# A change to a kernel

A Trainium2 kernel in raw Bass. Each change is traced through the code before it is run; then its result is given, and at the end why.

## The inputs

From the reference program:

~~~python
kernel_name = 'mk_xattn_ffn_d1_seqx_r4_0881f4'
~~~

The reference program's inputs, by name, type and shape:

~~~text
x: float32 [4, 512, 512]
ctx_512: float32 [4, 512, 128]
L0_xattn_Wq: float32 [128, 128]
L0_xattn_Wk: float32 [128, 128]
L0_xattn_gamma_raw: float32 []
L0_ffn_router_weight: float32 [16, 512]
L0_ffn_router_bias: float32 [16]
L0_ffn_gate_up_proj: float32 [16, 512, 1024]
L0_ffn_gate_up_proj_bias: float32 [16, 1024]
L0_ffn_down_proj: float32 [16, 512, 512]
L0_ffn_down_proj_bias: float32 [16, 512]
~~~

## The kernel

This version passes the check below. Parts that the changes do not touch are left out, as marked.

~~~python
import concourse.bass as bass
from concourse import mybir
from contextlib import ExitStack
P = 128
NB, N, H = 4, 512, 512
C = 128
HEADS = 4
E, TOP_K, D = 16, 4, 512
RT = N // P
NT = NB * RT
TOKENS = NB * N
HC = H // P
# ... lines 13 to 20 left out
AIM = KEEP - 4.5
BIG = 2.0 ** 100
UNROLL = 4
FROZEN = UNROLL
EARLY = NB - 1
TILES = -(-(TOKENS * TOP_K // P + E - 1 + FROZEN) // UNROLL) * UNROLL
SLOTS = E * TOKENS
GU = 2 * D
WIDE = GU + H
TABLE = TILES + 4
LAPS = TILES // UNROLL
SURE = TOKENS * TOP_K // P // UNROLL - 1
# ... lines 33 to 39 stand in the diff
DIRECT = FROZEN + 1
X_UNIT = 2.0 ** 11
def across_dma(T):
    return T - DIRECT + 1
def xattn_moe_kernel(nc, x, ctx_in, wq, wk, gamma_raw, rw, rb, gup, gupb, dwn, dwnb, out):
    f32r = mybir.dt.float32r
    fp32, u32, i32 = mybir.dt.float32, mybir.dt.uint32, mybir.dt.int32
    fp16 = mybir.dt.float16
    ALU = mybir.AluOpType
    ACT = mybir.ActivationFunctionType
    AX = mybir.AxisListType
    x_v = x.rearrange("b (r p) h -> p (b r) h", p=P)
# ... lines 52 to 56 left out
    slot_d = nc.dram_tensor("slot_rows", [SLOTS + P, 2], u32, kind="Internal").ap()
    ctx = ExitStack()
    with ctx:
        def sb(name, shape, dt=fp32):
            return ctx.enter_context(nc.sbuf_tensor(name, shape, dt))
        def sem(name):
            return ctx.enter_context(nc.semaphore(name))
# ... lines 64 to 72 left out
        ps_rw = ps_m[:, 128:128 + HC * E]
# ... lines 74 to 80 left out
        raw_w = sb("raw_w", [P, HC, WIDE])
        bgu = sb("bgu", [P, 3, GU])
        gslot = sb("gslot", [P, UNROLL, 2], u32)
# ... lines 84 to 90 left out
        half_bytes = 2 * HC * WIDE * 4
# ... lines 92 to 102 left out
        w = tile_sb("w", [P, 2, 2, HC, WIDE], f32r)
# ... lines 104 to 106 left out
        xh, xl = tile_sb("xh", [P, 2, H], f32r), tile_sb("xl", [P, 2, H], f32r)
# ... lines 108 to 129 left out
        rwT = sb("rwT", [P, HC * E])
# ... lines 131 to 159 left out
        pads = (SLOTS + P) // P
# ... lines 161 to 163 left out
        xn2 = sb("xn2", [P, RT, N])
# ... lines 165 to 173 left out
        ek = sb("ek", [P, RT, TOP_K])
        dl = sb("dl", [P, RT, TOP_K])
        ex = sb("ex", [P, RT, TOP_K])
        ex_n = sb("ex_n", [P, RT, TOP_K])
        den = sb("den", [P, RT])
        score = sb("score", [P, RT, TOP_K])
        hot = sb("hot", [P, RT, TOP_K, E])
        hotv = sb("hotv", [P, RT, TOP_K, E])
        onehot = sb("onehot", [P, RT, E])
        before = sb("before", [P, NT + 1, E])
        dense = sb("dense", [P, RT, E])
        dense_s = sb("dense_s", [P, RT, BD_ROWS])
# ... lines 186 to 203 stand in the diff
                     "a_done", "at_ps", "x1_done", "var1", "sd1", "aff1", "base_done", "var2", "sd2", "aff2",
# ... lines 205 to 211 stand in the diff
        x_in = [sem(f"x_in{b}") for b in range(NB)]
# ... lines 213 to 218 stand in the diff
            if known(T, FROZEN) and row == 0:
                return 0
            cell = tile_tab[0:1, row, T:T + 1] if isinstance(T, int) else tile_tab[0:1, row, bass.ds(T, 1)]
            return eng.value_load(cell, min_val=0, max_val=(1 << 24) - 1)
        def field(eng, value, name):
            at_bit, bits, most = FIELDS[name]
            if isinstance(value, int):
                return (value >> at_bit) & ((1 << bits) - 1)
            return nc.s_assert_within(eng.snap((value >> at_bit) & ((1 << bits) - 1)), 0, most,
                                      skip_runtime_bounds_check_because="the table is built within these bounds")
        def final_lap(eng):
# ... lines 230 to 235 stand in the diff
        @block.sync
        def _(sp):
            sp.dma_start(wq_sb[:], wq).then_inc(S["const_in"], 16)
            sp.dma_start(wk_sb[:], wk).then_inc(S["const_in"], 16)
            sp.dma_start(ctx_sb[:, 0:RT, :], ctx_v[:, 0:RT, :]).then_inc(S["ctx_in_s"], 16)
            sp.dma_start(rw_sb[:], rw).then_inc(S["const_in"], 16)
            sp.dma_start(rb_sb[:], rb.rearrange("(a e) -> a e", a=1).broadcast_to([P, E])).then_inc(S["const_in"], 16)
            sp.dma_start(gam[:, 0:1], gamma_raw.rearrange("(a e) -> a e", a=1).broadcast_to([P, 1])).then_inc(S["const_in"], 16)
            sp.dma_start(ctx_sb[:, RT:NT, :], ctx_v[:, RT:NT, :]).then_inc(S["ctx_rest_in"], 16)
            for b in range(NB):
                sp.dma_start(x_sb[:, b * RT:(b + 1) * RT, :], x_v[:, b * RT:(b + 1) * RT, :]).then_inc(x_in[b], 16)
            sp.wait_ge(S["zeroed"], 2)
            for row in (0, 32, 64):
                sp.dma_start(bd_raw[row:row + E, :], dwnb).then_inc(S["bd_in"], 16)
            sp.wait_ge(S["dve_c"], 3)
            sp.dma_start(slot_d.rearrange("(p a) t -> p a t", p=P), pad_rows.bitcast(u32)).then_inc(S["pad_out"], 16)
            sp.dma_start(xn_d[TOKENS:TOKENS + P, :], zero_rows).then_inc(S["pad_out"], 16)
            sp.dma_start(xn_d[EARLY * N:TOKENS, :].rearrange("(r p) h -> p r h", p=P),
                         zero_rows.unsqueeze(1).broadcast_to([P, RT, H])).then_inc(S["pad_out"], 16)
            def load_half(e, h, bias_at, trio=0, j=0):
# ... lines 256 to 258 left out
                done, at = S[f"raw_in{h}"], RAW[h] * (e if isinstance(e, int) else j)
                for c in range(HALF * h, HALF * (h + 1)):
                    if c % HALF:
                        if not isinstance(e, int):
                            sp.wait_ge(done, 3 * RAW[h] * trio + at)
                        elif e:
                            sp.wait_ge(done, at)
                    sp.dma_start(raw_w[:, c, 0:GU], gate_up[:, c, :]).then_inc(done, 16)
                    sp.dma_start(raw_w[:, c, GU:WIDE], down[:, c, :]).then_inc(done, 16)
                    at += 32
                    if c == 0:
                        sp.dma_start(bgu[:, bias_at, :], bias.broadcast_to([P, GU])).then_inc(done, 16)
# ... lines 271 to 273 left out
            for b in range(NB):
                rows = slice(b * N, (b + 1) * N)
                if b == EARLY:
                    sp.wait_ge(S["scat"], 16 * RT * TOP_K * EARLY)
                    for k in range(FROZEN):
                        sp.dma_start(gslot[:, k, :], slot_d[k * P:(k + 1) * P, :]).then_inc(gslot_in[k], 16)
                        sp.dma_start(aslot[:, k, :], slot_d[k * P:(k + 1) * P, :]).then_inc(aslot_in[k], 16)
                sp.wait_ge(S["xn2_done"], RT * (b + 1))
                sp.dma_start(xn_d[rows, :].rearrange("(r p) h -> p r h", p=P), xn2[:]).then_inc(S["xn2_out"], 16)
                if b == EARLY:
                    sp.wait_ge(gathered[0], 16)
                    for h in range(2):
                        sp.wait_ge(S["lo_done"], HALF * (h + 1))
                        load_half(1, h, 1)
                sp.wait_ge(S["bo_done"], RT * (b + 1))
                sp.dma_start(out_v[rows, :].rearrange("(r p) h -> p r h", p=P), x_sb[:, b * RT:(b + 1) * RT, :]).then_inc(S["acc_out"], 16)
            sp.wait_ge(S["words_done"], 1)
            for row in range(2):
# ... lines 292 to 301 stand in the diff
                    sp.wait_ge(S["lo_done"], HC * (e - 1) + HALF * (h + 1))
                    load_half(e, h, e % 3)
            with sp.Fori(1, (E - 1) // 3) as trio:
                for j in range(1, 4):
                    for h in range(2):
                        sp.wait_ge(S["lo_done"], HC * 3 * trio + (HC * (j - 1) + HALF * (h + 1)))
                        load_half(3 * trio + j, h, j % 3, trio, j)
            sp.wait_ge(S["all_added"], 1)
        @block.gpsimd
        def _(pool):
            c = S["pool_c"]
            pool.memset(ident[:], 0.0).then_inc(c, 1)
            pool.memset(lower[:], 1.0).then_inc(c, 1)
            pool.memset(ones[:], 1.0).then_inc(c, 1)
            pool.wait_ge(c, 3)
            pool.affine_select(out=ident[:], in_=ident[:], compare_op=ALU.not_equal, fill=1.0, base=0,
                               pattern=[[-1, P]], channel_multiplier=1).then_inc(c, 1)
            pool.affine_select(out=lower[:], in_=lower[:], compare_op=ALU.is_gt, fill=0.0, base=0,
                               pattern=[[1, P]], channel_multiplier=-1).then_inc(c, 1)
            kw = dict(allow_small_or_imprecise_dtypes=True)
            pool.iota(iota_e[:], pattern=[[1, E]], base=0, channel_multiplier=0, **kw).then_inc(c, 1)
# ... lines 323 to 329 stand in the diff
            pool.memset(bd_raw[:], 0.0).then_inc(S["zeroed"], 1)
            pool.memset(dense_s[:], 0.0).then_inc(S["zeroed"], 1)
            n = [0]
            def link(ins):
                n[0] += 1
                ins.then_inc(S["pchain"], 1)
                pool.wait_ge(S["pchain"], n[0])
            scattered = [0]
            def scatter(batches, count):
                for k in range(scattered[0], min(scattered[0] + count, batches * RT * TOP_K)):
                    if k == 0:
# ... lines 341 to 352 left out
            for b in range(NB):
                for it, gain in enumerate(GAINS):
                    for h in range(2):
                        rr = slice(2 * h, 2 * h + 2)
                        pool.wait_ge(S["counted"], RT * (PASSES * b + it) + 2 * h + 2)
                        link(pool.tensor_scalar(step_u[:, h, 0:2], signs[:, b % 2, rr], float(N - 2 * AIM),
# ... lines 359 to 365 left out
            pool.wait_ge(S["xn2_out"], 16 * EARLY)
            pool.wait_ge(S["ctxT_ps"], NB)
            def gather(T, k):
                pool.wait_ge(gslot_in[k], slot_count(T, k))
                if not known(T, UNROLL):
                    if direct(T - UNROLL):
                        pool.wait_ge(S["xT_ps"], T - UNROLL + 1)
                    else:
                        pool.wait_ge(S["x16_low"], across_dma(T - UNROLL))
                pool.sem_inc(S["turn"], 1)
                pool.indirect_dma_start(xg[:, k, :], None, xn_d,
                                        bass.IndirectOffsetOnAxis(gslot[:, k, 0:1], 0)).then_inc(gathered[k], 16)
# ... lines 378 to 384 stand in the diff
                pool.wait_ge(S["y_done"], T + 1)
                if not known(T):
                    pool.wait_ge(S["added"], 16 * T)
                pool.sem_inc(S["turn"], 1)
                pool.indirect_dma_start(out_v, bass.IndirectOffsetOnAxis(aslot[:, k, 0:1], 0),
# ... lines 390 to 397 stand in the diff
                gather(T, T)
# ... lines 399 to 408 stand in the diff
            for T in range(FROZEN, UNROLL * SURE):
                step(T, T % UNROLL)
            with pool.Fori(SURE, final + 1) as lap:
                for k in range(UNROLL):
                    step(UNROLL * lap + k, k)
# ... lines 414 to 424 stand in the diff
            n = [0]
            def link(ins):
                n[0] += 1
                ins.then_inc(S["achain"], 1)
                act.wait_ge(S["achain"], n[0])
            act.wait_ge(S["const_in"], 80)
            nc.scalar.activation(gam[:, 1:2], gam[:, 0:1], ACT.Sigmoid).then_inc(S["gam_done"], 1)
            def ctx_copy(b):
                act.wait_ge(S["ctxT_ps"], b + 1)
                if b:
                    act.wait_ge(S["k_ps"], b)
# ... lines 436 to 485 left out
            def norm(b):
                act.wait_ge(S["aff2"], b + 1)
                if b:
                    act.wait_ge(S["xn2_out"], 16 * b)
                for r in range(RT):
                    nc.scalar.activation(xn2[:, r, :], x_sb[:, RT * b + r, :], ACT.Identity,
# ... lines 492 to 501 left out
            def beside_search(b, it):
# ... lines 503 to 511 left out
                if b >= 2:
# ... lines 513 to 516 left out
                    if it == 5 and b + 1 < NB:
# ... lines 518 to 525 left out
            for b in range(NB):
                if b + 1 < NB:
# ... lines 528 to 532 left out
                if b + 2 < NB:
                    deviations(b + 2)
                if b + 1 < NB:
                    gates(b + 1)
                norm(b)
                if b == NB - 2:
                    exponentials(b)
                    for c in range(HC):
                        act.wait_ge(S[f"raw_in{c // HALF}"], RAW[c // HALF])
                        nc.scalar.copy(w[:, 0, 0, c, :], raw_w[:, c, :]).then_inc(S["hi_done"], 1)
                    routed(b)
            def load_slots(tile, k, buf, done):
                act.dma_start(buf[:, k, :], slot_d[bass.ds(tile * P, P), :]).then_inc(done[k], 16)
            def high_x(T, k):
# ... lines 547 to 567 stand in the diff
                    act.wait_ge(S["y_ps"], T)
                nc.scalar.copy(hh[:, k % 2, :], ps_h[:]).then_inc(S["hh_done"], 1)
            def sigmoid(T, k):
                act.wait_ge(S["gc_done"], T + 1)
                if not known(T):
                    act.wait_ge(S["h_done"], T)
                nc.scalar.activation(sg[:], gc[:], ACT.Sigmoid, scale=ALPHA).then_inc(S["sg_done"], 1)
            def scale_y(T, k):
                act.wait_ge(aslot_in[k], slot_count(T, k))
                act.wait_ge(S["y_ps"], T + 2)
                if not known(T, 2):
                    act.wait_ge(S["added"], 16 * (T - 1))
                nc.scalar.mul(yb[:, k % 2, :], ps_y[k % 2][:],
                              aslot[:, k, 1:2].bitcast(fp32)).then_inc(S["y_done"], 1)
            def split_first(h):
                act.wait_ge(S[f"raw_in{h}"], 2 * RAW[h])
                act.wait_ge(S["acc_out"], 16 * NB)
                for c in range(HALF * h, HALF * (h + 1)):
                    nc.scalar.copy(w[:, 1, 0, c, :], raw_w[:, c, :]).then_inc(S["hi_done"], 1)
            def split_high(own, when):
                for h in range(2):
                    with act.If(field(act, own, f"{when}_{h}")):
                        buf = 1 - field(act, own, "buffer")
                        act.wait_ge(S[f"raw_in{h}"], RAW[h] * field(act, own, "expert") + 2 * RAW[h])
                        act.wait_ge(S["y_ps"], field(act, own, "start") + 1)
                        for c in range(HALF * h, HALF * (h + 1)):
                            nc.scalar.copy(w[:, bass.ds(buf, 1), 0, c, :].rearrange("p a d -> p (a d)"),
                                           raw_w[:, c, :]).then_inc(S["hi_done"], 1)
            def step(T, k):
# ... lines 597 to 610 stand in the diff
                if not known(T, FROZEN):
                    split_high(own, "late")
                elif T >= FROZEN - 2:
                    split_first(T - (FROZEN - 2))
                if not known(T, 3):
                    act.wait_ge(S["added"], 16 * (T - 2))
                if known(T, FROZEN) and T == FROZEN - 1:
                    act.wait_ge(S["table_in"], 32)
                    offs = word(act, 1, T)
                if not known(T, FROZEN - 1):
                    load_slots(field(act, offs, "slots_1"), (k + 1) % UNROLL, aslot, aslot_in)
            high_x(0, 0)
            exponentials(EARLY)
            routed(EARLY)
            for T in range(FROZEN):
                step(T, T)
            act.wait_ge(S["table_done"], 1)
            final = final_lap(act)
            for T in range(FROZEN, UNROLL * SURE):
                step(T, T % UNROLL)
            with act.Fori(SURE, final + 1) as lap:
                for k in range(UNROLL):
                    step(UNROLL * lap + k, k)
            high_h(UNROLL * final + (UNROLL - 1), UNROLL - 1)
            scale_y(UNROLL * final + (UNROLL - 1), UNROLL - 1)
        @block.tensor
        def _(pe):
# ... lines 638 to 642 left out
            for c in range(HC):
# ... lines 644 to 669 left out
            def router_products(b, r):
                pe.wait_ge(S["xt_done"], RT * b + r + 1)
                for c in range(HC):
                    last = nc.tensor.matmul(ps_logit[:, r * E:(r + 1) * E], xn2T[:, r, c * P:(c + 1) * P],
                                            rwT[:, c * E:(c + 1) * E], start=(c == 0), stop=(c == HC - 1))
# ... lines 675 to 694 left out
            def bias_rows(b):
                pe.wait_ge(S["scT_done"], b + 1)
                pe.wait_ge(S["s_done"], RT * min(b + 3, NB))
# ... lines 698 to 705 left out
            for c in range(HC):
                last = nc.tensor.matmul(ps_rw[:, 0:E], ones[:], rwT[:, c * E:(c + 1) * E], start=(c == 0), stop=(c == HC - 1))
# ... lines 708 to 712 left out
            for b in range(NB):
# ... lines 714 to 730 left out
                for r in range(RT):
# ... lines 732 to 735 left out
                    for c in range(HC):
# ... lines 737 to 744 left out
                if b + 1 < NB:
# ... lines 746 to 750 left out
            def tr_x(T, k):
                pe.wait_ge(gathered[k], slot_count(T, k))
                if not known(T):
                    pe.wait_ge(S["xl_done"], T)
                for c in range(HC):
                    last = T_(ps_x[:, c * P:(c + 1) * P], xg[:, k, c * P:(c + 1) * P], ident[:])
                last.then_inc(S["xT_ps"], 1)
            def tr_h(T, k):
                pe.wait_ge(S["h_done"], T + 1)
                if not known(T):
                    pe.wait_ge(S["hl_done"], T)
                for c in range(HC):
                    last = T_(ps_h[:, c * P:(c + 1) * P], hb[:, k % 2, c * P:(c + 1) * P], ident[:])
                last.then_inc(S["hT_ps"], 1)
            def product(out_ps, high, low, buf, cols):
                n_mm = 3 * HC
                m = 0
                for c in range(HC):
# ... lines 769 to 775 left out
            def gate_up(T, k, half, buf):
                cols = slice(half * 512, (half + 1) * 512)
                last = product(psG[k % 2][:, cols], xh[:, k % 2, :], xl[:, k % 2, :], buf, cols)
                if half:
                    last.then_inc(S["gu_ps"], 1)
            def down(T, k, buf):
                pe.wait_ge(S["hl_done"], T + 1)
                if not known(T, 2):
                    pe.wait_ge(S["y_done"], T - 1)
                product(ps_y[k % 2][:], hh[:, k % 2, :], hl[:, k % 2, :], buf, slice(GU, WIDE)).then_inc(S["y_ps"], 1)
            def step(T, k):
                own = word(pe, 0, T)
                buf, need = field(pe, own, "buffer"), HC * field(pe, own, "expert") + HC
                pe.wait_ge(S["lo_done"], need)
                if not direct(T):
                    pe.wait_ge(S["xh_done"], T + 1)
                pe.wait_ge(S["xl_done"], T + 1)
                if not known(T, 2):
                    pe.wait_ge(S["gu_read"], T - 1)
                gate_up(T, k, 0, buf)
                if known(T):
# ... lines 797 to 799 left out
                if direct(T + 1):
                    tr_x(T + 1, (k + 1) % UNROLL)
                if known(T):
                    bias_rows(EARLY)
                if known(T, 2) and T == 1:
                    pe.wait_ge(S["bo_done"], NT)
                gate_up(T, k, 1, buf)
                if not known(T):
                    down(T - 1, (k - 1) % UNROLL, field(pe, own, "buffer_before"))
            tr_x(0, 0)
            rank(EARLY)
            for T in range(FROZEN):
# ... lines 812 to 814 left out
            final = final_lap(pe)
            for T in range(FROZEN, UNROLL * SURE):
                step(T, T % UNROLL)
            with pe.Fori(SURE, final + 1) as lap:
                for k in range(UNROLL):
                    step(UNROLL * lap + k, k)
            last_tile = UNROLL * final + (UNROLL - 1)
            buf = field(pe, word(pe, 0, last_tile), "buffer")
# ... lines 823 to 825 left out
        def _(dve):
            n = [0]
            V = nc.vector
            def link(ins):
                n[0] += 1
                ins.then_inc(S["chain"], 1)
                dve.wait_ge(S["chain"], n[0])
# ... lines 833 to 847 left out
            V.tensor_copy(payload[:, :, 0].rearrange("p (i k) -> p i k", k=TOP_K),
                          token_id[:].bitcast(u32).unsqueeze(2).broadcast_to([P, NT, TOP_K])).then_inc(S["dve_c"], 1)
# ... lines 850 to 882 left out
            def thresholds(b):
# ... lines 884 to 895 left out
                link(V.tensor_scalar(above[:], above[:], 1.0 / BIG, float(KEEP - 1), ALU.mult, ALU.add))
                link(V.scalar_tensor_tensor(out=above[:], in0=tied[:], scalar=float(N), in1=above[:], op0=ALU.mult, op1=ALU.add))
                link(V.tensor_tensor(pick[:], iota8[:].unsqueeze(1).broadcast_to([P, RT, 8]),
                                     above[:].unsqueeze(2).broadcast_to([P, RT, 8]), ALU.is_equal))
# ... lines 900 to 903 left out
            def settle(b):
                dve.wait_ge(S["ok_ps"], b + 1)
                link(V.tensor_reduce(okf[:], ps_ok, AX.X, ALU.add))
                link(V.tensor_scalar(oki[:], okf[:], float(P * RT), None, ALU.is_lt))
# ... lines 908 to 916 left out
                            dve.drain()
                        V.max(top8[:, r, :], work[:, 0, :])
                        dve.drain()
                        V.tensor_copy(thr[:, r:r + 1], top8[:, r, (KEEP - 1) % 8:(KEEP - 1) % 8 + 1])
                        dve.drain()
            def add_bias(b, r):
                dve.wait_ge(S["xn2_done"], RT * b + r + 1)
                dve.wait_ge(S["bd_ps"], RT * b + r + 1)
                V.tensor_tensor(x_sb[:, RT * b + r, :], ps_bias[b][r], x_sb[:, RT * b + r, :], ALU.add).then_inc(S["bo_done"], 1)
            def low_x(T, k):
                if direct(T):
                    dve.wait_ge(S["xh_done"], T + 1)
# ... lines 929 to 937 stand in the diff
                V.scalar_tensor_tensor(out=x16[:, k % 2, H:2 * H], in0=xg[:, k, :], scalar=X_UNIT,
                                       in1=x16[:, k % 2, 0:H], op0=ALU.mult, op1=ALU.subtract).then_inc(S["x16_low"], 1)
            def low_h(T, k):
                dve.wait_ge(S["hh_done"], T + 1)
                V.tensor_tensor(hl[:, k % 2, :], ps_h[:], hh[:, k % 2, :].bitcast(fp32),
                                ALU.subtract).then_inc(S["hl_done"], 1)
            def gate(T, k, bias):
                dve.wait_ge(S["gu_ps"], T + 1)
                V.tensor_tensor(gu[:], psG[k % 2][:], bgu[:, bass.ds(bias, 1), :].rearrange("p a d -> p (a d)"),
                                ALU.add).then_inc(S["gu_read"], 1)
                dve.wait_ge(S["gu_read"], T + 1)
                gv = gu[:].rearrange("p (d t) -> p t d", t=2)
                V.tensor_scalar(gc[:], gv[:, 0, :], LIMIT, None, ALU.min).then_inc(S["gc_done"], 1)
                V.tensor_scalar(uc[:], gv[:, 1, :], LIMIT, -LIMIT, ALU.min, ALU.max).then_inc(S["gated"], 1)
                dve.wait_ge(S["gated"], 2 * T + 1)
                dve.wait_ge(S["gc_done"], T + 1)
# ... lines 954 to 956 left out
                dve.wait_ge(S["sg_done"], T + 1)
                if not known(T, 2):
                    dve.wait_ge(S["hT_ps"], T - 1)
                V.tensor_tensor(hb[:, k % 2, :], h1[:], sg[:], ALU.mult).then_inc(S["h_done"], 1)
            def split_first(h):
                for c in range(HALF * h, HALF * (h + 1)):
                    dve.wait_ge(S["hi_done"], HC + c + 1)
                    V.tensor_tensor(w[:, 1, 1, c, :], raw_w[:, c, :], w[:, 1, 0, c, :].bitcast(fp32),
                                    ALU.subtract).then_inc(S["lo_done"], 1)
            def split_low(own):
                for h in range(2):
                    early, late = FIELDS[f"early_{h}"][0], FIELDS[f"late_{h}"][0]
                    with dve.If(dve.snap(((own >> early) & 1) + ((own >> late) & 1))):
                        buf = dve.snap(1 - field(dve, own, "buffer"), min_val=0, max_val=1)
                        need = HC * field(dve, own, "expert") + HC
                        for c in range(HALF * h, HALF * (h + 1)):
                            dve.wait_ge(S["hi_done"], need + (c + 1))
                            V.tensor_tensor(w[:, bass.ds(buf, 1), 1, c, :].rearrange("p a d -> p (a d)"), raw_w[:, c, :],
                                            w[:, bass.ds(buf, 1), 0, c, :].rearrange("p a d -> p (a d)").bitcast(fp32),
                                            ALU.subtract).then_inc(S["lo_done"], 1)
            def step(T, k):
                own = word(dve, 0, T)
# ... lines 979 to 986 stand in the diff
                elif T >= FROZEN - 2:
                    split_first(T - (FROZEN - 2))
            x_statistics(0)
            sim_statistics(0)
            first_guess(0)
            dve.wait_ge(S["ctxT_ps"], 2)
            V.tensor_copy(ctxT[:], ps_q[:]).then_inc(S["ctxT_done"], 1)
            dve.wait_ge(S["q_ps"], 2)
            V.tensor_copy(qT[:], ps_q[:]).then_inc(S["qk_done"], 1)
            dve.wait_ge(S["k_ps"], 2)
            V.tensor_copy(kT[:], ps_k[:]).then_inc(S["qk_done"], 1)
# ... lines 998 to 1007 left out
            for b in range(NB):
                dve.wait_ge(S["sig_done"], RT * (b + 1))
                for r in range(RT):
                    V.scalar_tensor_tensor(out=A[:, r, :], in0=sim[:, b % 2, r, :], scalar=thr[:, r:r + 1],
                                           in1=A[:, r, :], op0=ALU.is_ge, op1=ALU.mult).then_inc(S["a_done"], 1)
# ... lines 1013 to 1034 left out
                if b + 2 < NB:
                    x_statistics(b + 2)
                if b == EARLY:
                    for c in range(HC):
                        dve.wait_ge(S["hi_done"], c + 1)
                        V.tensor_tensor(w[:, 0, 1, c, :], raw_w[:, c, :], w[:, 0, 0, c, :].bitcast(fp32),
                                        ALU.subtract).then_inc(S["lo_done"], 1)
                if b + 2 < NB:
                    sim_statistics(b + 2)
                if b + 1 < NB:
                    thresholds(b + 1)
                if b + 2 < NB:
# ... lines 1047 to 1066 left out
                V.tensor_tensor(dl[:], best[:, :, 0:TOP_K], best[:, :, 0:1].broadcast_to([P, RT, TOP_K]),
# ... lines 1068 to 1070 left out
                link(V.tensor_tensor(hot[:].rearrange("p r k e -> p (r k) e"),
                                     iota_e[:].unsqueeze(1).broadcast_to([P, RT * TOP_K, E]),
                                     ek[:].rearrange("p r k -> p (r k)").unsqueeze(2).broadcast_to([P, RT * TOP_K, E]),
# ... lines 1074 to 1088 left out
                link(V.tensor_tensor(score[:], ex[:], den[:].unsqueeze(2).broadcast_to([P, RT, TOP_K]), ALU.mult))
                dve.wait_ge(S["rank_ps"], b + 1)
                link(V.tensor_tensor(pos[:], ps_rank.rearrange("p (r e) -> p r e", e=E),
                                     slot0_e[:].unsqueeze(1).broadcast_to([P, RT, E]), ALU.add))
                link(V.tensor_tensor(hotv[:], hot[:], pos[:].unsqueeze(2).broadcast_to([P, RT, TOP_K, E]), ALU.mult))
# ... lines 1094 to 1096 left out
                if b == EARLY - 1:
                    link(V.tensor_scalar(short[:], ps_cnt[:, 0:1], -1.0, float(FROZEN * P), ALU.mult, ALU.add))
                    link(V.tensor_scalar(short[:], short[:], 0.0, None, ALU.max))
                V.tensor_copy(payload[:, sl, 1].bitcast(fp32), score[:].rearrange("p r k -> p (r k)")).then_inc(S["payload_done"], 1)
                link(V.tensor_tensor(hotv[:].rearrange("p r k e -> p (r k) e"), hot[:].rearrange("p r k e -> p (r k) e"),
                                     score[:].rearrange("p r k -> p (r k)").unsqueeze(2).broadcast_to([P, RT * TOP_K, E]),
# ... lines 1103 to 1105 left out
                if b + 1 < NB:
# ... lines 1107 to 1109 left out
                V.tensor_copy(dense_s[:, :, 0:64].rearrange("p r (t e) -> p r t e", t=2)[:, :, :, 0:E].bitcast(f32r),
                              dense[:].unsqueeze(2).broadcast_to([P, RT, 2, E])).then_inc(S["dense_high"], 1)
                dve.wait_ge(S["dense_high"], b + 1)
                V.tensor_tensor(dense_s[:, :, 64:64 + E], dense[:], dense_s[:, :, 0:E], ALU.subtract).then_inc(S["dense_split"], 1)
                if b == EARLY - 1:
                    send(V.tensor_tensor(slot0_e[:, 0:1], slot0_e[:, 0:1], short[:], ALU.add))
                    link(V.tensor_tensor(fill[:, 0:1], fill[:, 0:1], short[:], ALU.add))
            dve.wait_ge(S["rank_ps"], NB)
            V.tensor_tensor(til_i[:], ps_cnt, fill[:], ALU.add).then_inc(S["cnt_read"], 1)
            dve.wait_ge(S["cnt_read"], 1)
            link(V.tensor_scalar(til_i[:], til_i[:], 7, None, ALU.arith_shift_right))
            link(V.tensor_scalar(til[:], til_i[:], 1.0, None, ALU.max))
            link(V.tensor_tensor_scan(cum[:], ones[:, 0:E], til[:], 0.0, ALU.mult, ALU.add))
            send(V.tensor_scalar(room[:], til[:], -1.0, float(TOKENS // P), ALU.mult, ALU.add))
# ... lines 1124 to 1136 stand in the diff
                link(V.tensor_tensor(held[:, 0:2, :], past[:, 0:2, :], turns[:], ALU.mult))
                send(V.tensor_reduce(flag[:, 0:1], held[:, 0:2, :], AX.XY, ALU.add))
                send(V.tensor_tensor(block_at[:], block_at[:], near[:], ALU.add))
                link(V.tensor_tensor(move[:], which[:, 1:5], which[:, 0:4], ALU.subtract))
                nth, splits, stays, second = flag[:, 1:2], flag[:, 2:3], flag[:, 3:4], flag[:, 4:5]
                last, last_1, last_2 = move[:, 1:2], move[:, 2:3], move[:, 3:4]
                send(V.scalar_tensor_tensor(out=nth, in0=which[:, 1:2], scalar=-float(TOKENS // P), in1=block_at[:, 1:2],
                                            op0=ALU.mult, op1=ALU.add))
                send(V.tensor_tensor(splits, last, last_1, ALU.max))
                link(V.tensor_scalar(stays, last, -1.0, 1.0, ALU.mult, ALU.add))
                send(V.scalar_tensor_tensor(out=splits, in0=splits, scalar=3.0, in1=last_2, op0=ALU.mult, op1=ALU.max))
                send(V.scalar_tensor_tensor(out=second, in0=last_1, scalar=1.0, in1=stays, op0=ALU.add, op1=ALU.mult))
                link(V.tensor_scalar(block_at[:], block_at[:], float(SLOTS // P), None, ALU.min))
# ... lines 1150 to 1156 stand in the diff
                link(V.scalar_tensor_tensor(out=splits, in0=which[:, 1:2], scalar=float(E - 1), in1=splits,
                                            op0=ALU.is_lt, op1=ALU.mult))
                V.scalar_tensor_tensor(out=words[:, 0:1], in0=splits, scalar=float(1 << FIELDS["early_0"][0]),
                                       in1=flag[:, 0:1], op0=ALU.mult, op1=ALU.add).then_inc(S["words_done"], 1)
                V.tensor_scalar(laps_tab[:], total_i[0:1, :], 2, None, ALU.arith_shift_right).then_inc(S["table_done"], 1)
            table_words()
            step(1, 1)
            step(2, 2)
            step(3, 3)
            dve.wait_ge(S["table_in"], 32)
            dve.wait_ge(S["table_done"], 1)
            final = final_lap(dve)
            for T in range(FROZEN, UNROLL * SURE):
                step(T, T % UNROLL)
            with dve.Fori(SURE, final + 1) as lap:
                for k in range(UNROLL):
                    step(UNROLL * lap + k, k)
            low_h(UNROLL * final + (UNROLL - 1), UNROLL - 1)
# ... lines 1175 to 1195 left out
~~~

## The check

Each version is built for the chip and then run in the instruction-level simulator with its race detector on. The run must end, and the outputs must be finite and agree with the reference within bounds. A version can fail by a data race, a semaphore race, a deadlock, NaN or inf, wrong values, a read of memory that it has not written, or a refusal by the build. The simulator fills memory that was never written with NaN and refuses most reads of bytes that still belong to an earlier tile. The race detector takes semaphore waits and drains, with what follows from them, as order. Queue order serves between TensorE's matmuls and transposes, except in the row-tile case below; on another engine it does not order a compute instruction's write after an earlier compute instruction's read, whatever the distance. It also counts as data races, when nothing orders them, two engines on one PSUM bank and 32-partition quadrant, reads included; two matmuls from different row tiles of one tiling mode into one bank and quadrant; and two Pool instructions in which different Q7 cores both read or both write the same 16 partitions, the cores being counted from each operand's start partition. A wait on an engine's compute instruction covers its earlier compute instructions. Most reads of SBUF or PSUM bytes last written under another tensor's name are refused, padding included.

## Change 1, to the kernel above

~~~diff
--- before.py
+++ after.py
@@ -33,7 +33,7 @@
 FIELDS = {"expert": (0, 4, E - 1), "buffer": (0, 1, 1), "early_0": (4, 1, 1), "early_1": (5, 1, 1),
           "late_0": (6, 1, 1), "late_1": (7, 1, 1), "start": (8, 7, TILES), "bias": (15, 2, 2),
           "buffer_before": (17, 1, 1),
-          "slots_1": (0, 9, SLOTS // P), "slots_4": (9, 9, SLOTS // P)}
+          "slots_1": (0, 9, SLOTS // P), "slots_5": (9, 9, SLOTS // P)}
 HALF = HC // 2
 BD_ROWS = 64 + E
 RAW = (32 * HALF + 16, 32 * HALF)
@@ -186,18 +186,18 @@
         denseT = sb("denseT", [BD_ROWS, RT * P], f32r)
         pos = sb("pos", [P, RT, E])
         posk = sb("posk", [P, RT, TOP_K])
-        near = sb("near", [P, 6])
+        near = sb("near", [P, 7])
         turns = sb("turns", [P, 2, E])
         til_i = sb("til_i", [P, E], i32)
         til, cum, room = sb("til", [P, E]), sb("cum", [P, E]), sb("room", [P, E])
         spare = hotv[:].rearrange("p r k e -> p (r k e)")
-        past, held = (spare[:, i * 6 * E:(i + 1) * 6 * E].rearrange("p (t e) -> p t e", e=E) for i in range(2))
-        which, block_at = sb("which", [P, 6]), sb("block_at", [P, 6])
+        past, held = (spare[:, i * 7 * E:(i + 1) * 7 * E].rearrange("p (t e) -> p t e", e=E) for i in range(2))
+        which, block_at = sb("which", [P, 7]), sb("block_at", [P, 7])
         move, flag = sb("move", [P, 4]), sb("flag", [P, 8])
         total_i = sb("total_i", [P, 1], i32)
         words = sb("words", [P, 2], i32)
         x16 = sb("x16", [P, 2, 2 * H], fp16)
-        xT16 = sb("xT16", [P, 2, 2 * HC, P], fp16)
+        xT16 = xn2[:].rearrange("p r n -> p (r n)").bitcast(fp16).rearrange("p (k c t) -> p k c t", k=UNROLL, t=P)
         S = {}
         for name in ("const_in", "ctx_in_s", "ctx_rest_in", "pad_out", "pool_c", "dve_c", "rsum_ps", "zeroed", "bd_in", "bd_high", "bd_split", "dense_high", "dense_split", "wT_ps", "wT_done", "gam_done",
                      "ctxT_ps", "ctxT_done", "q_ps", "k_ps", "qk_done", "s_ps", "s_done", "sig_done",
@@ -205,7 +205,7 @@
                      "xn2_done", "xn2_out", "xt_ps", "xt_done", "logit_ps", "dl_done", "ex_done", "hot_done",
                      "rank_ps", "dense_done", "scT_ps", "scT_done", "bd_ps", "bo_done", "acc_out", "slots_done",
                      "payload_done", "scat", "chain", "words_done", "cnt_read", "table_in", "table_done", "guess_done", "counted", "moved", "ok_done", "ok_ps",
-                     "raw_in0", "raw_in1", "hi_done", "lo_done", "xT_ps", "x16_high", "x16_low", "x16_across", "xh_done", "xl_done", "gu_ps", "gu_read", "gc_done", "sg_done",
+                     "raw_in0", "raw_in1", "hi_done", "lo_done", "xT_ps", "x16_high", "x16_low", "xh_done", "xl_done", "gu_ps", "gu_read", "gc_done", "sg_done",
                      "h_done", "hT_ps", "hh_done", "hl_done", "y_ps", "y_done", "added",
                      "gated", "all_added", "achain", "pchain", "turn"):
             S[name] = sem(name)
@@ -213,6 +213,7 @@
         gslot_in = [sem(f"gslot_in{k}") for k in range(UNROLL)]
         aslot_in = [sem(f"aslot_in{k}") for k in range(UNROLL)]
         gathered = [sem(f"gathered{k}") for k in range(UNROLL)]
+        turned = [sem(f"turned{k}") for k in range(UNROLL)]
         def known(T, below=1):
             return isinstance(T, int) and T < below
         def word(eng, row, T):
@@ -230,6 +231,9 @@
             return eng.value_load(laps_tab[0:1, 0:1], min_val=SURE, max_val=LAPS - 1)
         def direct(T):
             return known(T, DIRECT)
+        def turn_count(T, k):
+            done = slot_count(T, k) - 16
+            return done if k else done - 16
         def slot_count(T, k):
             return 16 * ((T - k) // UNROLL + 1) if isinstance(T, int) else 4 * (T - k) + 16
         block = ctx.enter_context(nc.Block())
@@ -292,10 +296,10 @@
                 sp.dma_start(tile_tab[0:1, row, :], words[0:TABLE, row:row + 1]).then_inc(S["table_in"], 16)
             sp.wait_ge(S["table_in"], 32)
             sp.wait_ge(S["scat"], 16 * RT * TOP_K * NB)
-            for T in range(UNROLL):
-                k = T
-                sp.wait_ge(gathered[k], 16)
-                tile = field(sp, word(sp, 1, T), "slots_4")
+            for T in range(FROZEN, FROZEN + UNROLL + 1):
+                k = T % UNROLL
+                sp.wait_ge(gathered[k], 16 * (T // UNROLL))
+                tile = field(sp, word(sp, 1, T - 1), "slots_1") if T == FROZEN else field(sp, word(sp, 1, T - 5), "slots_5")
                 sp.dma_start(gslot[:, k, :], slot_d[bass.ds(tile * P, P), :]).then_inc(gslot_in[k], 16)
             for e in range(2, min(4, E)):
                 for h in range(2):
@@ -323,7 +327,7 @@
             pool.iota(slot0_e[:], pattern=[[TOKENS, E]], base=0, channel_multiplier=0, **kw).then_inc(c, 1)
             pool.iota(token_id[:], pattern=[[P, NT]], base=0, channel_multiplier=1).then_inc(c, 1)
             pool.iota(pad_i, pattern=[[1, (SLOTS + P) // P]], base=0, channel_multiplier=1).then_inc(c, 1)
-            pool.iota(near[:], pattern=[[1, 6]], base=-1, channel_multiplier=1, **kw).then_inc(c, 1)
+            pool.iota(near[:], pattern=[[1, 7]], base=-1, channel_multiplier=1, **kw).then_inc(c, 1)
             pool.memset(fill[:], float(P - 1)).then_inc(c, 1)
             pool.memset(turns[:], 0.0).then_inc(c, 1)
             pool.iota(iota8[:], pattern=[[1, 8]], base=0, channel_multiplier=0, **kw).then_inc(c, 1)
@@ -378,7 +382,7 @@
             def upper_x(T, k):
                 pool.wait_ge(gathered[k], slot_count(T, k))
                 if not direct(T - 2):
-                    pool.wait_ge(S["x16_across"], 16 * across_dma(T - 2))
+                    pool.wait_ge(turned[(k - 2) % UNROLL], turn_count(T - 2, (k - 2) % UNROLL))
                 pool.sem_inc(S["turn"], 1)
                 pool.tensor_scalar(x16[:, k % 2, 0:H], xg[:, k, :], X_UNIT, None, ALU.mult).then_inc(S["x16_high"], 1)
             def add(T, k):
@@ -390,8 +394,8 @@
                                         yb[:, k % 2, :], None, bounds_check=TOKENS - 1, oob_is_err=False,
                                         compute_op=ALU.add).then_inc(S["added"], 16)
             def step(T, k):
-                gather(T + 3, (k + 3) % UNROLL)
-                upper_x(T + 2, (k + 2) % UNROLL)
+                gather(T + 4, k)
+                upper_x(T + 3, (k + 3) % UNROLL)
                 if not known(T):
                     add(T - 1, (k - 1) % UNROLL)
             for T in range(FROZEN):
@@ -399,10 +403,11 @@
             scatter(NB, NT * TOP_K)
             pool.wait_ge(S["xn2_out"], 16 * NB)
             pool.wait_ge(S["acc_out"], 16 * NB)
+            gather(FROZEN, 0)
             for T in range(1, FROZEN):
-                gather(T + 3, (T + 3) % UNROLL)
-                if not direct(T + 2):
-                    upper_x(T + 2, (T + 2) % UNROLL)
+                gather(T + 4, T)
+                if not direct(T + 3):
+                    upper_x(T + 3, (T + 3) % UNROLL)
                 add(T - 1, T - 1)
             pool.wait_ge(S["table_done"], 1)
             final = final_lap(pool)
@@ -414,11 +419,14 @@
             add(UNROLL * final + (UNROLL - 1), UNROLL - 1)
             pool.wait_ge(S["added"], 16 * UNROLL * final + 16 * UNROLL)
             pool.sem_inc(S["all_added"], 1)
-            for k in range(3):
+            for k in range(UNROLL):
                 pool.wait_ge(gathered[k], 16 * final + 32)
             pool.wait_ge(aslot_in[0], 16 * final + 32)
-            pool.wait_ge(gslot_in[3], 16 * final + 32)
-            pool.wait_ge(S["x16_across"], 64 * final + 16 * across_dma(UNROLL + 1))
+            pool.wait_ge(gslot_in[0], 16 * final + 48)
+            pool.wait_ge(turned[0], 16 * final)
+            pool.wait_ge(turned[1], 16 * final + 16)
+            pool.wait_ge(turned[2], 16 * final + 16)
+            pool.wait_ge(turned[3], 16 * final)
             pool.sem_inc(S["turn"], 1)
         @block.scalar
         def _(act):
@@ -547,21 +555,23 @@
                 if direct(T):
                     act.wait_ge(S["xT_ps"], T + 1)
                 else:
-                    act.wait_ge(S["x16_across"], 16 * across_dma(T))
+                    act.wait_ge(turned[k], turn_count(T, k))
                 if not known(T, 2):
                     act.wait_ge(S["gu_ps"], T - 1)
                 if direct(T):
                     nc.scalar.copy(xh[:, k % 2, :], ps_x[:]).then_inc(S["xh_done"], 1)
                 else:
-                    nc.scalar.mul(xh[:, k % 2, :], xT16[:, k % 2, 0:HC, :].rearrange("p c t -> p (c t)"),
+                    nc.scalar.mul(xh[:, k % 2, :], xT16[:, k, 0:HC, :].rearrange("p c t -> p (c t)"),
                                   1.0 / X_UNIT).then_inc(S["xh_done"], 1)
             def turn_x(T, k):
                 act.wait_ge(S["x16_low"], across_dma(T))
-                if not direct(T - 2):
-                    act.wait_ge(S["xh_done"], T - 1)
-                    act.wait_ge(S["xl_done"], T - 1)
+                if known(T, DIRECT + 1):
+                    act.wait_ge(S["xn2_out"], 16 * NB)
+                if not direct(T - UNROLL):
+                    act.wait_ge(S["xh_done"], T - 3)
+                    act.wait_ge(S["xl_done"], T - 3)
                 act.sem_inc(S["turn"], 1)
-                act.dma_start_transpose(xT16[:, k % 2, :, :], x16[:, k % 2, :]).then_inc(S["x16_across"], 16)
+                act.dma_start_transpose(xT16[:, k, :, :], x16[:, k % 2, :]).then_inc(turned[k], 16)
             def high_h(T, k):
                 act.wait_ge(S["hT_ps"], T + 1)
                 if not known(T, 2):
@@ -597,14 +607,14 @@
                 offs = 0
                 if not known(T, FROZEN):
                     own, offs = word(act, 0, T), word(act, 1, T)
-                    load_slots(field(act, offs, "slots_4"), k, gslot, gslot_in)
+                    load_slots(field(act, offs, "slots_5"), (k + 1) % UNROLL, gslot, gslot_in)
                 if not known(T):
                     high_h(T - 1, (k - 1) % UNROLL)
                 high_x(T + 1, (k + 1) % UNROLL)
                 if not known(T, FROZEN):
                     split_high(own, "early")
-                if not direct(T + 2):
-                    turn_x(T + 2, (k + 2) % UNROLL)
+                if not direct(T + 3):
+                    turn_x(T + 3, (k + 3) % UNROLL)
                 sigmoid(T, k)
                 if not known(T):
                     scale_y(T - 1, (k - 1) % UNROLL)
@@ -929,9 +939,9 @@
                     V.tensor_tensor(xl[:, k % 2, :], ps_x[:], xh[:, k % 2, :].bitcast(fp32),
                                     ALU.subtract).then_inc(S["xl_done"], 1)
                 else:
-                    dve.wait_ge(S["x16_across"], 16 * across_dma(T))
+                    dve.wait_ge(turned[k], turn_count(T, k))
                     dve.wait_ge(S["gu_ps"], T - 1)
-                    V.tensor_scalar(xl[:, k % 2, :], xT16[:, k % 2, HC:2 * HC, :].rearrange("p c t -> p (c t)"),
+                    V.tensor_scalar(xl[:, k % 2, :], xT16[:, k, HC:2 * HC, :].rearrange("p c t -> p (c t)"),
                                     1.0 / X_UNIT, None, ALU.mult).then_inc(S["xl_done"], 1)
             def lower_x(T, k):
                 dve.wait_ge(S["x16_high"], across_dma(T))
@@ -979,8 +989,8 @@
                 if not known(T):
                     low_h(T - 1, (k - 1) % UNROLL)
                 low_x(T + 1, (k + 1) % UNROLL)
-                if not direct(T + 2):
-                    lower_x(T + 2, (k + 2) % UNROLL)
+                if not direct(T + 3):
+                    lower_x(T + 3, (k + 3) % UNROLL)
                 gate(T, k, field(dve, own, "bias"))
                 if not known(T, FROZEN):
                     split_low(own)
@@ -1124,13 +1134,13 @@
             send(V.scalar_tensor_tensor(out=turns[:, 1, :], in0=til[:], scalar=float(1 << FIELDS["start"][0]),
                                         in1=turns[:, 1, :], op0=ALU.mult, op1=ALU.add))
             send(V.tensor_scalar(total_i[:], cum[:, E - 1:E], -1.0, None, ALU.add))
-            link(V.tensor_tensor(past, near[:].unsqueeze(2).broadcast_to([P, 6, E]),
-                                 cum[:].unsqueeze(1).broadcast_to([P, 6, E]), ALU.is_ge))
+            link(V.tensor_tensor(past, near[:].unsqueeze(2).broadcast_to([P, 7, E]),
+                                 cum[:].unsqueeze(1).broadcast_to([P, 7, E]), ALU.is_ge))
             low_x(1, 1)
             for r in range(RT):
                 add_bias(EARLY, r)
             send(V.tensor_reduce(which[:], past, AX.X, ALU.add))
-            link(V.tensor_tensor(held, past, room[:].unsqueeze(1).broadcast_to([P, 6, E]), ALU.mult))
+            link(V.tensor_tensor(held, past, room[:].unsqueeze(1).broadcast_to([P, 7, E]), ALU.mult))
             send(V.tensor_reduce(block_at[:], held, AX.X, ALU.add))
             gate(0, 0, 0)
             def table_words():
@@ -1150,7 +1160,7 @@
                 send(V.scalar_tensor_tensor(out=splits, in0=nth, scalar=0.0, in1=splits, op0=ALU.is_equal, op1=ALU.mult))
                 send(V.scalar_tensor_tensor(out=second, in0=nth, scalar=1.0, in1=second, op0=ALU.is_equal, op1=ALU.mult))
                 send(V.scalar_tensor_tensor(out=stays, in0=nth, scalar=2.0, in1=stays, op0=ALU.is_equal, op1=ALU.mult))
-                link(V.scalar_tensor_tensor(out=words[:, 1:2], in0=block_at[:, 5:6], scalar=float(1 << FIELDS["slots_4"][0]),
+                link(V.scalar_tensor_tensor(out=words[:, 1:2], in0=block_at[:, 6:7], scalar=float(1 << FIELDS["slots_5"][0]),
                                             in1=block_at[:, 2:3], op0=ALU.mult, op1=ALU.add))
                 link(V.scalar_tensor_tensor(out=second, in0=stays, scalar=2.0, in1=second, op0=ALU.mult, op1=ALU.add))
                 link(V.scalar_tensor_tensor(out=splits, in0=splits, scalar=4.0, in1=second, op0=ALU.mult, op1=ALU.add))
~~~

### Trace

1. Inventory, in diff order.
- FIELDS: `slots_4` becomes `slots_5`, with the same bits 9..17.
- `near`, `which`, `block_at` go from 6 to 7 columns; `past`/`held` become 7*E slices of `hotv`.
- `xT16` stops being its own tensor of two buffers and becomes a view of `xn2` with four.
- `x16_across` goes; `turned[0..3]` and `turn_count` come.
- SP: loads `gslot` for tiles 4..8, formerly 4..7.
- Pool: `near` iota 7 wide; `upper_x` waits on `turned`; gather runs 4 ahead, upper_x 3 ahead; an extra `gather(FROZEN, 0)`; new tail waits.
- Act: `high_x`, `turn_x` and `load_slots` follow. DVE: `low_x`, `lower_x` and the table follow.

2. Shapes. `xn2` is [P, 4, 512] fp32, 8192 bytes, so 4096 fp16; with k=4 and t=128, c is 8 = 2*HC, which matches the old [2*HC, P] per buffer. `hotv` holds 4*4*16 = 256 elements; 2*7*16 = 224 fits. `slots_5` is capped at SLOTS//P = 256, which fits 9 bits; 256*512+256 is exact in fp32. SBUF use shrinks by about 4 KiB.

3. Table columns. `near` starts at -1, so column 2 is T+1 and column 6 is T+5. The word takes `block_at[:, 6:7]` and `block_at[:, 2:3]`, as the names say. A tile past the total has `block_at` at least 256 and is capped by the `min` line.

4. `turn_count`. Transposes start at tile 5. T=5, k=1: slot_count 32, minus 16 gives 16, the first increment. T=6 and T=7 also give 16. T=8, k=0: 48-16-16 = 16, also the first on `turned[0]`. T=9 gives 32. The symbolic form 4*(T-k)+16 continues identically. Every index agrees.

5. Does the view over `xn2` race with old users? Act's `norm` writes it, SP's store reads it. `turn_x(5)`, the first transpose, carries `act.wait_ge(S["xn2_out"], 16 * NB)`; that covers all four stores and the norms they waited on (`xn2_done`). Act has gone through `exponentials(EARLY)` and `routed(EARLY)`; their waits are left out. However, `turn_x` itself waits `x16_low`, which rests on Pool's `upper_x(5)`, after Pool's full scatter and `acc_out`. The scattered positions and payloads derive from the logits. The bytes read later were written by the transposes under the same name.

6. Reuse of `xT16[k]`. Tile T overwrites T-4. `turn_x(9)` waits xh_done >= 6 and xl_done >= 6, that is tile 5's reads on both engines. `turn_x(5..8)` skip these, since T-4 is direct and used no slot. Correct.

7. `x16` has still two buffers. `upper_x(7)` waits `turned[1] >= 16`, the transpose of tile 5. DVE's read for tile 5 came before that transpose through `x16_low`. `lower_x(7)` follows `x16_high` 3, so its write into the other half inherits the order.

8. First trips on Pool, is there a cycle? After gathers 0..3, scatter and acc_out, `gather(4,0)` needs gslot_in[0] >= 32 and xT_ps >= 1. SP's T=4 load needs gathered[0] >= 16 and the table; DVE runs `table_words()` before `step(1, 1)`. T=1: gather(5), then add(0), which needs y_done 1 from act step 1. T=2: gather(6) needs xT_ps 3, `tr_x(2)` in PE step 1; upper_x(5); add(1). Act step 2 blocks in turn_x(5) on x16_low 1, from DVE step 2, from Pool T=2 before its add(1). So no circle: add(0) needed only act step 1. T=3: gather(7), upper_x(6) after add(1), whose y_done 2 comes in act step 2 after turn_x(5). Act step 3's turn_x(6) then proceeds.

9. Step 4. gather(8,0) needs gslot_in[0] >= 48: frozen, SP T=4, SP T=8. SP's T=8 waits gathered[0] >= 32, gather(4), already issued. It also needs xT_ps 5, `tr_x(4)` in PE step 3. upper_x(7) needs turned[1] 16, started in act step 2. The SP loop sits before `load_half` of expert 2 but waits on no add, so weight loading is not caught in it.

10. Middle trip T: Pool gathers T+4, whose slots act loaded in step T-1, and waits x16_low for tile T, done in DVE step T-3. upper_x(T+3) needs turned of T+1, act step T-2. Act's turn_x(T+3) needs Pool step T up to upper_x, behind add(T-2), y_done from act step T-1. Every dependence points to work ahead in its queue.

11. Does act overwrite `gslot[(k+1) % 4]` while gather(T+1) still reads it? In step T-1 act's turn_x(T+2) waited x16_low, resting on upper_x(T+2); Pool had before that passed `gathered` for T+1 in upper_x(T+1). At T=4, the load of tile 9 into slot 1 follows gather(5) by the same chain, and gslot_in[1] had 32 already, so SP and act increments cannot meet one wait together.

12. `xg[k]` reuse: gather(T+4) waits x16_low T-4, DVE's read of tile T, itself after Pool's read through x16_high. gather(4..8) wait xT_ps 1..5, PE's reads. Closed for both kinds of tile.

13. Could a late DMA increment satisfy an older wait on `turned[k]`? Act's own, DVE's (xl_done) and Pool's wait for T-4 (in upper_x(T-2), earlier than x16_high of T) all precede turn_x(T). Similarly SP's waits on gathered precede the loads that the next gather needs.

14. Transposes still issue from act alone, so no second transposing stream appears; the Trainium skill's DMA page warns only of two streams, or remote writes, together.

15. Tail, last tile 4f+3. Gathers reach 4f+7: each slot f+2 times, 16f+32. gslot loads reach 4f+8: slot 0 has f+3, 16f+48. Transposes reach 4f+6: slot 0 from 8 to 4f+4 is f, slots 1 and 2 are f+1, slot 3 from 7 to 4f+3 is f. All four constants match.

16. Left-out lines might name `x16_across` or `slots_4`; every printed use is replaced, and nothing printed suggests another.

17. Weighing: no fault found. The riskiest access is the first transpose into `xn2`, closed by the wait on `xn2_out` at 16*NB; next is the start-up order, closed by step 8. The forecast is that it should pass.

Verdict before the run: it passes the check (chance of passing: 88 in 100).

### Result

The version passed the check. It also gave the right result on a Trainium2 chip.

## Why change 1 passed

A near version failed with a semaphore race:

~~~text
SemaphoreRace: Pool (I-1026) waits for semaphore $169 x16_across >= 16, which can be met by Activation (I-2435) (incremented it to 16) and also by Activation (I-2454) (incremented it to 32): on hardware the wait may pass after either.
~~~

From that version to this one (the hunks that bear on the fault; 2 others are left out):

~~~diff
--- before.py
+++ after.py
@@ -214,4 +214,5 @@
         aslot_in = [sem(f"aslot_in{k}") for k in range(UNROLL)]
         gathered = [sem(f"gathered{k}") for k in range(UNROLL)]
+        turned = [sem(f"turned{k}") for k in range(UNROLL)]
         def known(T, below=1):
             return isinstance(T, int) and T < below
@@ -231,4 +232,7 @@
         def direct(T):
             return known(T, DIRECT)
+        def turn_count(T, k):
+            done = slot_count(T, k) - 16
+            return done if k else done - 16
         def slot_count(T, k):
             return 16 * ((T - k) // UNROLL + 1) if isinstance(T, int) else 4 * (T - k) + 16
@@ -379,5 +383,5 @@
                 pool.wait_ge(gathered[k], slot_count(T, k))
                 if not direct(T - 2):
-                    pool.wait_ge(S["x16_across"], 16 * across_dma(T - 2))
+                    pool.wait_ge(turned[(k - 2) % UNROLL], turn_count(T - 2, (k - 2) % UNROLL))
                 pool.sem_inc(S["turn"], 1)
                 pool.tensor_scalar(x16[:, k % 2, 0:H], xg[:, k, :], X_UNIT, None, ALU.mult).then_inc(S["x16_high"], 1)
@@ -549,5 +556,5 @@
                     act.wait_ge(S["xT_ps"], T + 1)
                 else:
-                    act.wait_ge(S["x16_across"], 16 * across_dma(T))
+                    act.wait_ge(turned[k], turn_count(T, k))
                 if not known(T, 2):
                     act.wait_ge(S["gu_ps"], T - 1)
@@ -565,5 +572,5 @@
                     act.wait_ge(S["xl_done"], T - 3)
                 act.sem_inc(S["turn"], 1)
-                act.dma_start_transpose(xT16[:, k, :, :], x16[:, k % 2, :]).then_inc(S["x16_across"], 16)
+                act.dma_start_transpose(xT16[:, k, :, :], x16[:, k % 2, :]).then_inc(turned[k], 16)
             def high_h(T, k):
                 act.wait_ge(S["hT_ps"], T + 1)
@@ -933,5 +940,5 @@
                                     ALU.subtract).then_inc(S["xl_done"], 1)
                 else:
-                    dve.wait_ge(S["x16_across"], 16 * across_dma(T))
+                    dve.wait_ge(turned[k], turn_count(T, k))
                     dve.wait_ge(S["gu_ps"], T - 1)
                     V.tensor_scalar(xl[:, k % 2, :], xT16[:, k, HC:2 * HC, :].rearrange("p c t -> p (c t)"),
~~~

The riskiest place is the transposes' completion. `turn_x(T + 3, ...)` now runs in act step T, while `high_x` for that tile comes in step T+2. `turn_x(6)` is issued in step 3, before `high_x(5)` waits in step 4, so two transposes can be in flight. In the earlier passing kernel both stood in step 4, with the wait first, so tile 5's transpose had finished before tile 6's was issued.

The near version counted both on `x16_across`. Pool I-1026 waits for 16, which I-2435 (to 16) or I-2454 (to 32) can meet; these are likely `upper_x(7)` and the transposes of tiles 5 and 6. The deciding rule stands in the message, and the Trainium skill's DMA page agrees: one semaphore per in-flight slot, because a later DMA's engine increments can fill an earlier one's count.

Here `.then_inc(turned[k], 16)` puts tiles 5 and 6 on different semaphores. On one `turned[k]` the next increment is four tiles later. `turn_x(9)` follows tile 5's waits on act and DVE through `xh_done` and `xl_done` >= 6. Pool's wait, in `upper_x(7)`, precedes `upper_x(9)`, on which `x16_low` for tile 9 rests.

The trace in hindsight. Step 13 decided it: it shows that all three waits for tile T-4 on `turned[k]` precede `turn_x(T)`. Step 4 supplies the counts; a recount gives 16 for tiles 5 to 8 and 32 for tile 9. Step 15's tail totals f, f+1, f+1, f add up to 4f+2 transposes, tiles 5 to 4f+6, which is right.

Step 13 did not say why a shared count would fail with tiles 5 and 6 in flight together; the near run shows that. Step 5 rested partly on left-out lines (the routing code), and step 16 on unseen uses of the old names. The pass settles both for the simulator, and the chip run gave the right result.

To carry over. When a change issues a DMA further ahead, check whether the next one on the same semaphore can start both before the previous one has completed and before every wait on the previous count has passed. If it can, give each in-flight slot its own semaphore, with its counts traced from first use to tail, or order the later issue behind those waits.
